# A change to a kernel

A Trainium2 kernel in raw Bass. Each change is traced through the code before it is run; then its result is given, and at the end why.

## The inputs

From the reference program:

~~~python
kernel_name = 'mk_seq_preln_d2_jaxref_r8_9a6016'
~~~

The reference program's inputs, by name, type and shape:

~~~text
L0_attn_x: float32 [16, 256, 128]
L0_attn_Wq: float32 [8, 8]
L0_attn_Wk: float32 [8, 8]
L0_attn_Wv: float32 [8, 8]
L0_attn_Wu: float32 [128, 128]
L0_attn_bu: float32 [128]
L0_ffn_gate_weight: float32 [8, 128]
L0_ffn_w1: float32 [8, 512, 128]
L0_ffn_b1: float32 [8, 512]
L0_ffn_w2: float32 [8, 128, 512]
L0_ffn_b2: float32 [8, 128]
L1_attn_Wq: float32 [128, 128]
L1_attn_Wk: float32 [128, 128]
L1_attn_Wv: float32 [128, 128]
L1_attn_Wproj: float32 [128, 128]
L1_attn_alpha_raw: float32 [16]
L1_attn_beta_raw: float32 [16]
L1_ffn_w_gate: float32 [352, 128]
L1_ffn_w_up: float32 [352, 128]
L1_ffn_w_down: float32 [128, 352]
~~~

## The kernel

This version passes the check below. Parts that the changes do not touch are left out, as marked.

~~~python
from contextlib import ExitStack
import numpy as np
import concourse.bass as bass
from concourse import mybir
F32 = mybir.dt.float32
F32R = mybir.dt.float32r
BF16 = mybir.dt.bfloat16
I32 = mybir.dt.int32
ALU = mybir.AluOpType
ACT = mybir.ActivationFunctionType
AX = mybir.AxisListType
P = 128
B, T, D = 16, 256, 128
TOK = B * T
NT = TOK // P
H = 16
DH = D // H
# ... lines 18 to 21 left out
E, HID = 8, 512
CH = HID // P
NCH = E * CH
KTH = 4 * 128 * 6
INTER = 352
BLK = 16
LNCH = 4
LNT = NT // LNCH
C_ID, C_HM, C_MS, C_MT, C_ONES, C_SAME, C_COL, C_HMT, C_SEL, C_END = 0, 128, 144, 272, 400, 528, 656, 672, 800, 800 + E * P
# ... lines 31 to 56 left out
class Tally:
    def __init__(self, engine, sem):
        self.engine, self.sem, self.n, self.loop, self.per = engine, sem, 0, None, 0
# ... lines 60 to 66 left out
    def step(self, instruction):
        self.done(instruction)
        self.wait()
    def enter(self, i, per):
        self.loop, self.per, self.start = i, per, self.n
    def leave(self, times):
        assert self.n - self.start == self.per, (self.n - self.start, self.per)
        self.n, self.loop = self.start + times * self.per, None
def build(nc, t, stages=9):
    ctx = ExitStack()
    with ctx:
        def sb(name, shape, dt=F32):
            return ctx.enter_context(nc.sbuf_tensor(name, shape, dt))
        bank = [ctx.enter_context(nc.psum_tensor(f"bank{i}", [P, 512], F32)) for i in range(8)]
        const = sb("const", [P, C_END])
        ident = const[:, C_ID:C_ID + P]
# ... lines 83 to 87 left out
        def stage(name):
            s = ExitStack()
            return s, (lambda n, shape, dt=F32: s.enter_context(nc.sbuf_tensor(f"{name}_{n}", shape, dt))), \
                (lambda n: s.enter_context(nc.semaphore(f"{name}_{n}")))
        def layernorm(name, quantize=None):
            s, sbl, sem = stage(name)
            with s:
                xc = sbl("xc", [P, 2, LNT, D])
                sq = sbl("sq", [P, 2, LNT, D])
                centred, squared, summed, rooted = sem("centred"), sem("squared"), sem("summed"), sem("rooted")
                normed, turned, stored, chain = sem("normed"), sem("turned"), sem("stored"), sem("chain")
                with nc.Block() as block:
                    @block.vector
                    def _(dve):
                        v = Tally(dve, chain)
                        def centre(c):
# ... lines 104 to 107 left out
                            dve.tensor_tensor(xc[:, c % 2], tiles, mean.unsqueeze(2).broadcast_to((P, LNT, D)),
                                              ALU.add).then_inc(centred, 1)
                        def scale(c):
                            dve.wait_ge(squared, c + 1)
                            dve.tensor_reduce(stat[:, 1, c * LNT:(c + 1) * LNT], sq[:, c % 2], AX.X,
                                              ALU.add).then_inc(summed, 1)
# ... lines 114 to 120 left out
                            else:
                                v.step(scaled)
                                quantize(dve, v, sq[:, c % 2].rearrange("p k d -> p (k d)"), LNT * D).then_inc(normed, 1)
# ... lines 124 to 131 left out
                    def _(act):
                        def square(c):
                            act.wait_ge(centred, c + 1)
                            if c >= 2:
                                act.wait_ge(turned, c - 1)
                            act.activation(sq[:, c % 2], xc[:, c % 2], ACT.Square).then_inc(squared, 1)
                        def root(c):
                            act.wait_ge(summed, c + 1)
                            act.activation(stat[:, 2, c * LNT:(c + 1) * LNT], stat[:, 1, c * LNT:(c + 1) * LNT],
                                           ACT.Sqrt, bias=col(EPSC), scale=1.0 / D).then_inc(rooted, 1)
                        def store(c):
                            act.wait_ge(turned, c + 1)
                            for k in range(2):
                                at = (c * LNT + 4 * k) * P
                                act.activation(xnT[:, at:at + 512], bank[(2 * c + k) % 4][:, :],
                                               ACT.Identity).then_inc(stored, 1)
# ... lines 148 to 154 left out
                    def _(pe):
                        for c in range(LNCH):
                            pe.wait_ge(normed, c + 1)
                            if c >= 2:
                                pe.wait_ge(stored, 2 * (c - 1))
                            for k in range(LNT):
                                last = pe.transpose(bank[(2 * c + k // 4) % 4][:, (k % 4) * P:(k % 4 + 1) * P],
                                                    sq[:, c % 2, k, :], ident)
                            last.then_inc(turned, 1)
        def loads(engine, sem, pairs):
            for dst, src in pairs:
                engine.dma_start(dst, src).then_inc(sem, 16)
            engine.wait_ge(sem, 16 * len(pairs))
        def end():
            s, _, sem = stage("end")
            with s:
                written = sem("written")
                with nc.Block() as block:
                    @block.sync
                    def _(sp):
                        out = t["out"].rearrange("b (u p) d -> p (b u) d", p=P)
                        for c in range(LNCH):
# ... lines 177 to 182 stand in the diff
            wrep = sba("wrep", [DH, 3, H, DH])
            wcol = sba("wcol", [P, 3, DH])
            wqk = sba("wqk", [P, 2, G, P])
            wv = sba("wv", [P, P])
            wu = sba("wu", [P, P])
            wuT = sba("wuT", [P, P])
            bu = sba("bu", [1, P])
# ... lines 190 to 192 left out
            s_in, s_pe, s_dve = sem("in"), sem("prep_pe"), sem("prep_dve")
            with nc.Block() as block:
                @block.sync
                def _(sp):
                    xt = t["L0_attn_x"].rearrange("b (u p) d -> p (b u) d", p=P)
                    pairs = [(const[:, :], t["const"])]
                    pairs += [(wsmall[:, k, :], t[n]) for k, n in
# ... lines 200 to 206 stand in the diff
                    v = Tally(dve, s_dve)
                    dve.wait_ge(s_in, n_in)
                    v.done(dve.tensor_copy(wrep[:, :, :, :], wsmall[:, :, :].unsqueeze(2).broadcast_to((DH, 3, H, DH))))
                    v.done(dve.tensor_copy(maskS[:, :, :], const[:, C_MS:C_MS + P].unsqueeze(1).broadcast_to((P, 2, P))))
                    v.done(dve.tensor_copy(maskT[:, :, :], const[:, C_MT:C_MT + P].unsqueeze(1).broadcast_to((P, 2, P))))
                    v.done(dve.tensor_copy(identb[:, :], ident))
                    v.done(dve.memset(wqk[:, :, :, :], 0.0))
# ... lines 214 to 216 left out
                    for k in range(2):
                        for h in range(H):
                            g, r = h // R, h % R
                            out = wqk[:, k, g, 32 * r:32 * r + 24].rearrange("p (n o) -> p n o", n=3)
                            src = wcol[:, k, :].unsqueeze(1).broadcast_to((P, 3, DH))
# ... lines 222 to 227 left out
                def _(pe):
                    pe.wait_ge(s_in, n_in)
                    pe.wait_ge(s_dve, 1)
                    for k in range(3):
                        pe.matmul(bank[0][:, k * DH:(k + 1) * DH], wrep[:, k, :, :], const[0:DH, C_ID:C_ID + DH],
                                  start=True, stop=True)
                    pe.transpose(bank[1][:, 0:P], wu[:, :], ident).then_inc(s_pe, 1)
# ... lines 235 to 249 left out
            (v_full, vt_ready, vt_full, va_ready, qk_full, part, qk_ready, s_full, max_done, m_ready, mt_full, qm_ready,
             st_full, p_ready, p_used, u_ready, ut_full, yn_ready, yt_full, ynT_ready, out_full, x_done, zero, chain) = (
                sem(n) for n in ("v_full vt_ready vt_full va_ready qk_full part qk_ready s_full max_done m_ready "
# ... lines 253 to 260 left out
            def after(engine, signal, count):
                if not isinstance(count, int) or count > 0:
                    engine.wait_ge(signal, count)
            with nc.Block() as block:
                @block.tensor
                def _(pe):
# ... lines 267 to 338 left out
                    def phase(b, par, _=None):
                        first, final = isinstance(b, int) and b == 0, isinstance(b, int) and b > 0
# ... lines 341 to 405 left out
                def _(act):
# ... lines 407 to 415 left out
                    def split(n, g):
                        act.wait_ge(qk_full, n + 1)
                        after(act, qk_ready, n - 1)
                        act.activation(tmp[:, g % 2, 0, :], bank[1][:, 0:T], ACT.Identity, scale=col(QSGN))
                        act.activation(tmp[:, g % 2, 1, :], bank[1][:, T:2 * T], ACT.Identity, bias=col(KBIAS),
                                       scale=col(KSGN)).then_inc(part, 1)
                    def store_outputs(b, half):
# ... lines 423 to 425 left out
                        act.activation(usb[:, 2 * half:2 * half + 2, :].rearrange("p g t -> p (g t)"),
                                       bank[6 + half][:, :], ACT.Identity).then_inc(u_ready, 1)
                    def phase(b, par, _=None):
                        first, final = isinstance(b, int) and b == 0, isinstance(b, int) and b > 0
# ... lines 430 to 454 left out
                def _(dve):
                    v = Tally(dve, chain)
                    def join(n, par, g):
                        dve.wait_ge(part, n + 1)
                        after(dve, st_full, (n - 7) * R)
                        dve.scalar_tensor_tensor(out=qs[:, par, g, :], in0=bank[1][:, 0:T], scalar=col(QKEEP),
                                                 in1=tmp[:, g % 2, 0, :].bitcast(F32), op0=ALU.mult, op1=ALU.add)
                        dve.scalar_tensor_tensor(out=ks[:, par, g, :], in0=bank[1][:, T:2 * T], scalar=col(KKEEP),
                                                 in1=tmp[:, g % 2, 1, :].bitcast(F32), op0=ALU.mult,
                                                 op1=ALU.add).then_inc(qk_ready, 1)
# ... lines 465 to 468 left out
                    def columns(n, g):
# ... lines 470 to 475 left out
                        dve.tensor_tensor(m4[:, :, :, 25], mx[:, 1:3, heads], mh[:, :, heads].bitcast(F32),
                                          ALU.subtract).then_inc(m_ready, 1)
                    def with_max(n, par, g):
                        dve.wait_ge(mt_full, n + 1)
                        after(dve, st_full, (n - 1) * R)
                        dve.tensor_tensor(qm[:, g % 2, :], bank[0][:, 0:T], qs[:, par, g, :].bitcast(F32),
                                          ALU.add).then_inc(qm_ready, 1)
                    def divide(b, u):
# ... lines 484 to 486 left out
                        dve.tensor_tensor(yn[:, u, :, :], ut[:, :, 0:DH],
                                          rden[:, u, :].unsqueeze(2).broadcast_to((P, H, DH)),
                                          ALU.mult).then_inc(yn_ready, 1)
# ... lines 490 to 492 left out
                    def add(b):
                        dve.wait_ge(out_full, b + 1)
                        xt = x[:, bass.ts(b, 2), :]
                        dve.tensor_tensor(xt, bank[1][:, 0:2 * D].rearrange("p (u d) -> p u d", u=2), xt,
                                          ALU.add).then_inc(x_done, 1)
                    def phase(b, par, loop=None):
                        first, final = isinstance(b, int) and b == 0, isinstance(b, int) and b > 0
                        if loop is not None:
                            v.enter(loop, 2 * (2 * G + 2))
                        for g in range(G):
# ... lines 503 to 506 left out
                            for r in range(R):
                                if not (final and g >= 2):
                                    maxima(n + 2, (g + 2) % G, r)
                                if r == 0 and g == 2 and not first:
                                    divide(b - 1, 1)
                                elif r == 0 and g == 3 and not first:
                                    store_y(b - 1)
                                elif r == 1:
                                    if g == 1 and not first:
# ... lines 516 to 523 stand in the diff
                    dve.memset(mcols[:, :, :, :], 0.0).then_inc(zero, 1)
                    for k in range(2):
                        dve.memset(bank[6 + k][:, :], 0.0).then_inc(zero, 1)
                    for g in range(G):
                        join(g, 0, g)
                    for r in range(R):
                        maxima(0, 0, r)
# ... lines 531 to 536 left out
                    with dve.Fori(0, (B - 2) // 2) as i:
                        phase(i * 2 + 1, 1, i)
                        phase(i * 2 + 2, 0)
                        v.leave((B - 2) // 2)
                    phase(B - 1, 1)
                    for u in range(2):
                        divide(B - 1, u)
# ... lines 544 to 555 stand in the diff
            xh = sbf("xh", [P, TOK], F32R)
# ... lines 557 to 626 stand in the diff
                count = sbg("count", [P, 3])
                unitf = sbg("unitf", [P, 3])
                uniti = sbg("uniti", [P, 3], I32)
                flip = sbg("flip", [P, 1], I32)
                key = sbg("key", [P, 1], I32)
                cand = sbg("cand", [P, 3], I32)
                passed = sbg("passed", [P, 3])
# ... lines 634 to 636 left out
                l_full, xh_ready, counted, summed, g_ready, gt_full, gt_stored, chain = (
                    semg(n) for n in "l_full xh_ready counted summed g_ready gt_full gt_stored chain".split())
                with nc.Block() as block:
# ... lines 640 to 662 left out
                    def _(act):
                        for c in range(LNCH):
                            part = slice(c * LNT * P, (c + 1) * LNT * P)
                            act.activation(xh[:, part], xnT[:, part], ACT.Identity).then_inc(xh_ready, 1)
                        for k in range(NT // 4):
                            act.wait_ge(gt_full, k + 1)
                            act.activation(gT[:, k * 512:(k + 1) * 512], bank[2 + k % 4][0:2 * E, :],
                                           ACT.Identity).then_inc(gt_stored, 1)
                    @block.vector
                    def _(dve):
                        v = Tally(dve, chain)
                        dve.wait_ge(l_full, 1)
                        v.step(dve.tensor_copy(logits[:, :], bank[0][:, 0:NT * E]))
                        v.done(dve.memset(key[:, :], 0))
                        for j in range(3):
# ... lines 678 to 697 stand in the diff
                            dve.wait_ge(summed, i + 2)
                            v.step(dve.tensor_scalar(passed[:, :], bank[1][:, 0:3], KTH - 0.5, None, ALU.is_le,
                                                     ALU.add, accum_out=times[:, :]))
                            v.step(dve.tensor_scalar(more[:, :], times[:, :], unitf[:, 0:1], 4.0, ALU.mult, ALU.mult))
                            v.step(dve.tensor_tensor(key[:, :], key[:, :], more[:, :], ALU.bitwise_or))
# ... lines 703 to 709 stand in the diff
                        v.step(dve.tensor_tensor(key[:, :], key[:, :], more[:, :], ALU.bitwise_or))
                        v.step(dve.tensor_tensor(cand[:, 0:1], key[:, :], flip[:, :], ALU.bitwise_xor))
                        v.step(dve.scalar_tensor_tensor(out=gate[:, :], in0=logits[:, :], scalar=cand[:, 0:1].bitcast(F32),
                                                        in1=logits[:, :], op0=ALU.is_ge, op1=ALU.mult))
                        v.step(dve.tensor_copy(gh[:, :], gate[:, :]))
                        g3 = gate[:, :].rearrange("p (t e) -> p t e", e=E)
                        h3 = gh[:, :].rearrange("p (t e) -> p t e", e=E).bitcast(F32)
                        dve.tensor_copy(parts[:, :, 0:E], h3)
                        dve.tensor_tensor(parts[:, :, E:2 * E], g3, h3, ALU.subtract).then_inc(g_ready, 1)
                        for c in range(LNCH):
                            part = slice(c * LNT * P, (c + 1) * LNT * P)
# ... lines 721 to 806 stand in the diff
        with s:
            TB = 16
            SUB = 4
            NS = TB // SUB
            NB = 512
            NQ = NB // SUB
            wn = sbt("wn", [P, 4, D])
# ... lines 814 to 819 left out
            w_in, turned, stored, rates_full, sig, chain = (
                sem(n) for n in "w_in turned stored rates_full sig chain".split())
            with nc.Block() as block:
                @block.sync
                def _(sp):
                    loads(sp, w_in, [(wn[:, k, :], t["L1_attn_" + n]) for k, n in enumerate(("Wq", "Wk", "Wv", "Wproj"))]
                          + [(raw[:, k:k + 1], t[f"L1_attn_{n}_raw"].rearrange("(h a) -> h a", a=1))
                             for k, n in enumerate(("alpha", "beta"))])
                @block.tensor
                def _(pe):
                    pe.wait_ge(w_in, 16 * 6)
                    for k in range(4):
                        last = pe.transpose(bank[4][:, k * P:(k + 1) * P], wn[:, k, :], ident)
                    last.then_inc(turned, 1)
                    pe.matmul(bank[5][:, 0:2], const[0:H, C_HMT:C_HMT + P], raw[:, :], start=True,
                              stop=True).then_inc(rates_full, 1)
                @block.scalar
                def _(act):
                    act.wait_ge(rates_full, 1)
                    act.activation(rates[:, :], bank[5][:, 0:2], ACT.Sigmoid).then_inc(sig, 1)
                @block.vector
                def _(dve):
# ... lines 842 to 845 left out
                    dve.wait_ge(turned, 1)
# ... lines 847 to 857 left out
            with sp_:
# ... lines 859 to 864 left out
                (k_full, k_sq, n_full, rooted, v_full, v_ready, q_full, q_ready, k_ready, pk_ready, pq_ready, pp_full,
                 g_ready, h_ready, tri_ready, tri_used, zero, chain) = (
                    sem(n) for n in ("k_full k_sq n_full rooted v_full v_ready q_full q_ready k_ready pk_ready "
                                     "pq_ready pp_full g_ready h_ready tri_ready tri_used zero chain2").split())
                NC = TOK // NB
                def after(engine, signal, count):
                    if count > 0:
                        engine.wait_ge(signal, count)
                def steps_of(a, c):
                    return a[:, c * NB:(c + 1) * NB].rearrange("p (n t) -> p t n", t=SUB)
                with nc.Block() as block:
# ... lines 876 to 906 left out
                    def _(act):
                        def store_products(c):
                            after(act, tri_used, c - 1)
                            g2 = gk[:, c % 2].rearrange("p k n -> p (k n)")
                            at = slice(c * NQ, (c + 1) * NQ)
# ... lines 912 to 967 left out
                    def _(pool):
                        pool.memset(tri[:, :, :, :, :], 0.0).then_inc(zero, 1)
                        pool.wait_ge(zero, 1)
                        def spread(c):
                            pool.wait_ge(tri_ready, c + 1)
                            nb = NB // T
                            for st, (lo, hi) in enumerate(ST):
                                last = pool.tensor_copy(
                                    tri[:, nb * c:nb * (c + 1), :, st:, st].rearrange("p b n t -> p t (b n)"),
                                    gk[:, c % 2, lo:hi, :])
                            last.then_inc(tri_used, 1)
# ... lines 979 to 1014 left out
            def blocks(engine, phase):
                with engine.Fori(0, (NBLK - 2) // 2) as i:
                    for k in range(2):
                        phase(i * 2 + (k + 1), i * (2 * TB) + (k + 1) * TB, (k + 1) % 2)
            with nc.Block() as block:
                @block.tensor
                def _(pe):
                    def spread(n, t0):
# ... lines 1023 to 1051 left out
                    for k in range(NT // 4):
# ... lines 1053 to 1056 left out
                        for j in range(4):
                            at = (4 * k + j) * P
# ... lines 1059 to 1062 left out
                def _(act):
                    def evacuate(n, t0, par):
# ... lines 1065 to 1071 left out
                        for m in range(8):
# ... lines 1073 to 1078 left out
                            to = (kb if m < 4 else qb)[:, par].rearrange("p b t e -> p (b t) e")
# ... lines 1080 to 1189 left out
        s, sbq, sem = stage("fp4")
        with s:
# ... lines 1192 to 1202 left out
            def quantize(dve, v, data, n):
                nb = n // BLK
                blocks = data.rearrange("p (k c) -> p k c", c=BLK)
# ... lines 1206 to 1221 left out
            w_in, w_q, turned, stored, chain = (sem(n) for n in "w_in w_q turned stored chain".split())
            with nc.Block() as block:
                @block.sync
                def _(sp):
                    pairs = []
                    for k, n in enumerate(("gate", "up")):
                        w = t["L1_ffn_w_" + n]
                        pairs += [(wgn[0:m, k, j, :], w[at:at + m, :]) for j, (at, m) in enumerate(KC)]
                    loads(sp, w_in, pairs + [(wdn[:, :], t["L1_ffn_w_down"])])
# ... lines 1231 to 1246 left out
                def _(pe):
                    for k in range(2):
                        pe.wait_ge(w_q, k + 1)
                        for j, (at, m) in enumerate(KC):
                            last = pe.transpose(bank[k][:, at:at + m], wgn[0:m, k, j, :], ident[0:m, 0:m])
                        last.then_inc(turned, 1)
                    pe.wait_ge(w_q, 3)
                    for j, (at, m) in enumerate(KC):
                        last = pe.transpose(bank[2][0:m, j * D:(j + 1) * D], wdn[:, at:at + m], ident)
                    last.then_inc(turned, 1)
            layernorm("ln4", quantize)
            NB = 512
            NI = TOK // NB
# ... lines 1260 to 1262 left out
            hid = sbq("hid", [P, 2, 4, INTER])
# ... lines 1264 to 1266 left out
            def blocks(engine, phase):
                with engine.Fori(0, (NI - 2) // 2) as i:
                    for k in range(2):
                        phase(i * 2 + (k + 1), (k + 1) % 2)
            with nc.Block() as block:
                @block.tensor
                def _(pe):
# ... lines 1274 to 1300 left out
                    def phase(n, par):
                        expand(n + 1, 1 - par)
                        turn(n, par)
                        contract(n)
# ... lines 1305 to 1310 left out
                def _(act):
# ... lines 1312 to 1325 left out
                    def phase(n, par):
                        gates(n + 1)
                        store(n)
# ... lines 1329 to 1333 left out
                def _(pool):
                    def fetch(n, par):
                        if isinstance(n, int):
                            at = slice(n * NB, (n + 1) * NB)
                        else:
                            pool.wait_ge(gu_full, n * 4 - 4)
                            at = bass.ts(n, NB)
# ... lines 1341 to 1345 left out
                    def phase(n, par):
                        gate(n, par)
                        fetch(n + 1, 1 - par)
# ... lines 1349 to 1354 left out
                def _(dve):
# ... lines 1356 to 1359 left out
                    def add(n):
                        dve.wait_ge(d_full, n + 1)
                        xt = x[:, 4 * n:4 * n + 4, :] if isinstance(n, int) else x[:, bass.ts(n, 4), :]
                        dve.tensor_tensor(xt, bank[7][:, :].rearrange("p (u d) -> p u d", u=4), xt,
                                          ALU.add).then_inc(x_done, 1)
# ... lines 1365 to 1377 left out
                def _(sp):
                    out = t["out"].rearrange("b (u p) d -> p (b u) d", p=P)
                    with sp.Fori(0, NI) as i:
                        sp.wait_ge(x_done, i + 1)
                        sp.dma_start(out[:, bass.ts(i, 4), :], x[:, bass.ts(i, 4), :]).then_inc(written, 16)
                    sp.wait_ge(written, 16 * NI)
# ... lines 1384 to 1398 left out
~~~

## The check

Each version is built for the chip and then run in the instruction-level simulator with its race detector on. The run must end, and the outputs must be finite and agree with the reference within bounds. A version can fail by a data race, a semaphore race, a deadlock, NaN or inf, wrong values, a read of memory that it has not written, or a refusal by the build. The simulator fills memory that was never written with NaN and refuses most reads of bytes that still belong to an earlier tile.

## Change 1, to the kernel above

~~~diff
--- before.py
+++ after.py
@@ -177,6 +177,13 @@
                             sp.dma_start(out[:, c * LNT:(c + 1) * LNT, :],
                                          x[:, c * LNT:(c + 1) * LNT, :]).then_inc(written, 16)
                         sp.wait_ge(written, 16 * LNCH)
+        sw, sbw, semw = stage("ffnw")
+        w1n = sbw("w1n", [P, NCH, D])
+        w2n = sbw("w2n", [P, E, HID])
+        b1n = sbw("b1n", [NCH, P])
+        b2n = sbw("b2n", [E, D])
+        gwn = sbw("gwn", [E, D])
+        w_in = semw("w_in")
         s, sba, sem = stage("att")
         with s:
             wsmall = sba("wsmall", [DH, 3, DH])
@@ -200,7 +207,13 @@
                               enumerate(("L0_attn_Wq", "L0_attn_Wk", "L0_attn_Wv"))]
                     pairs += [(wu[:, :], t["L0_attn_Wu"]), (bu[:, :], t["L0_attn_bu"].rearrange("(a d) -> a d", a=1))]
                     pairs += [(x[:, c * LNT:(c + 1) * LNT, :], xt[:, c * LNT:(c + 1) * LNT, :]) for c in range(LNCH)]
-                    loads(sp, s_in, pairs)
+                    for dst, src in pairs:
+                        sp.dma_start(dst, src).then_inc(s_in, 16)
+                    for dst, src in ((b1n[:, :], t["L0_ffn_b1"].rearrange("e (c p) -> (e c) p", p=P)),
+                                     (b2n[:, :], t["L0_ffn_b2"]), (gwn[:, :], t["L0_ffn_gate_weight"]),
+                                     (w1n[:, :, :], t["L0_ffn_w1"].rearrange("e (c p) d -> p (e c) d", p=P)),
+                                     (w2n[:, :, :], t["L0_ffn_w2"].rearrange("e d h -> d e h"))):
+                        sp.dma_start(dst, src).then_inc(w_in, 16)
                 n_in = 16 * (6 + LNCH)
                 @block.vector
                 def _(dve):
@@ -516,8 +529,8 @@
                                         divide(b - 1, 0)
                                     if more:
                                         with_max(n + 1, par if g < G - 1 else 1 - par, (g + 1) % G)
-                            if not final:
-                                join(n + 4, 1 - par, g)
+                                elif r == 2 and not final:
+                                    join(n + 4, 1 - par, g)
                             if g == 3 and not first:
                                 add(b - 1)
                     dve.memset(va[:, :, :, :, DH:DH + 1], 1.0).then_inc(zero, 1)
@@ -544,12 +557,14 @@
                     store_y(B - 1)
                     add(B - 1)
         if stages < 2:
+            sw.close()
             return end()
         s, sbf, sem = stage("ffn")
         with s:
             w1h = sbf("w1h", [P, NCH, P], F32R)
             w1l = sbf("w1l", [P, NCH, P], F32R)
-            w2T = sbf("w2T", [P, NCH, D])
+            w2h = sbf("w2h", [P, NCH, D], F32R)
+            w2l = sbf("w2l", [P, NCH, D], F32R)
             b1T = sbf("b1T", [P, NCH])
             b2T = sbf("b2T", [P, E])
             gwT = sbf("gwT", [P, E])
@@ -557,70 +572,53 @@
             xl = sbf("xl", [P, TOK], F32R)
             gT = sbf("gT", [2 * E, TOK], F32R)
             selr = sbf("selr", [2 * E, E * P], F32R)
-            w_in, turned, high, stored = sem("w_in"), sem("turned"), sem("high"), sem("stored")
-            sw, sbw, _ = stage("ffnw")
-            with sw:
-                w1n = sbw("w1n", [P, NCH, D])
-                w2n = sbw("w2n", [P, E, HID])
-                b1n = sbw("b1n", [NCH, P])
-                b2n = sbw("b2n", [E, D])
-                gwn = sbw("gwn", [E, D])
-                with nc.Block() as block:
-                    @block.sync
-                    def _(sp):
-                        loads(sp, w_in, [
-                            (b1n[:, :], t["L0_ffn_b1"].rearrange("e (c p) -> (e c) p", p=P)),
-                            (b2n[:, :], t["L0_ffn_b2"]), (gwn[:, :], t["L0_ffn_gate_weight"]),
-                            (w1n[:, :, :], t["L0_ffn_w1"].rearrange("e (c p) d -> p (e c) d", p=P)),
-                            (w2n[:, :, :], t["L0_ffn_w2"].rearrange("e d h -> d e h"))])
-                    @block.tensor
-                    def _(pe):
-                        pe.wait_ge(w_in, 16 * 5)
-                        for n in range(NCH // 2 + 1):
-                            if n >= 4:
-                                pe.wait_ge(stored, n - 3)
-                            out = bank[n % 4]
-                            if n < NCH // 4:
-                                for k in range(4):
-                                    last = pe.transpose(out[:, k * P:(k + 1) * P], w1n[:, 4 * n + k, :], ident)
-                            elif n < NCH // 2:
-                                e = n - NCH // 4
-                                for k in range(4):
-                                    last = pe.transpose(out[:, k * P:(k + 1) * P], w2n[:, e, k * P:(k + 1) * P], ident)
-                            else:
-                                pe.transpose(out[:, 0:NCH], b1n[:, :], ident[0:NCH, 0:NCH])
-                                pe.transpose(out[:, NCH:NCH + E], b2n[:, :], ident[0:E, 0:E])
-                                last = pe.transpose(out[:, NCH + E:NCH + 2 * E], gwn[:, :], ident[0:E, 0:E])
-                            last.then_inc(turned, 1)
-                    @block.scalar
-                    def _(act):
-                        for n in range(NCH // 4):
-                            act.wait_ge(turned, n + 1)
-                            act.activation(w1h[:, 4 * n:4 * n + 4, :], bank[n % 4][:, :], ACT.Identity).then_inc(high, 1)
-                    @block.vector
-                    def _(dve):
-                        dve.tensor_copy(selr[:, :], const[0:2 * E, C_SEL:C_SEL + E * P])
-                        for n in range(NCH // 2):
-                            if n < NCH // 4:
-                                dve.wait_ge(high, n + 1)
-                                dve.tensor_tensor(w1l[:, 4 * n:4 * n + 4, :].rearrange("p a b -> p (a b)"), bank[n % 4][:, :],
-                                                  w1h[:, 4 * n:4 * n + 4, :].rearrange("p a b -> p (a b)").bitcast(F32),
-                                                  ALU.subtract).then_inc(stored, 1)
-                            else:
-                                e = n - NCH // 4
-                                dve.wait_ge(turned, n + 1)
-                                dve.tensor_copy(w2T[:, 4 * e:4 * e + 4, :].rearrange("p a b -> p (a b)"),
-                                                bank[n % 4][:, :]).then_inc(stored, 1)
-                        dve.wait_ge(turned, NCH // 2 + 1)
-                        out = bank[(NCH // 2) % 4]
-                        dve.tensor_copy(b1T[:, :], out[:, 0:NCH])
-                        dve.tensor_copy(b2T[:, :], out[:, NCH:NCH + E])
-                        dve.tensor_copy(gwT[:, :], out[:, NCH + E:NCH + 2 * E]).then_inc(stored, 1)
+            turned, high, stored = sem("turned"), sem("high"), sem("stored")
+            with nc.Block() as block:
+                @block.tensor
+                def _(pe):
+                    pe.wait_ge(w_in, 16 * 5)
+                    for n in range(NCH // 2 + 1):
+                        if n >= 4:
+                            pe.wait_ge(stored, n - 3)
+                        out = bank[n % 4]
+                        if n < NCH // 4:
+                            for k in range(4):
+                                last = pe.transpose(out[:, k * P:(k + 1) * P], w1n[:, 4 * n + k, :], ident)
+                        elif n < NCH // 2:
+                            e = n - NCH // 4
+                            for k in range(4):
+                                last = pe.transpose(out[:, k * P:(k + 1) * P], w2n[:, e, k * P:(k + 1) * P], ident)
+                        else:
+                            pe.transpose(out[:, 0:NCH], b1n[:, :], ident[0:NCH, 0:NCH])
+                            pe.transpose(out[:, NCH:NCH + E], b2n[:, :], ident[0:E, 0:E])
+                            last = pe.transpose(out[:, NCH + E:NCH + 2 * E], gwn[:, :], ident[0:E, 0:E])
+                        last.then_inc(turned, 1)
+                def parts(n):
+                    hi, lo = (w1h, w1l) if n < NCH // 4 else (w2h, w2l)
+                    at = 4 * (n % (NCH // 4))
+                    return [w[:, at:at + 4, :].rearrange("p a b -> p (a b)") for w in (hi, lo)]
+                @block.scalar
+                def _(act):
+                    for n in range(NCH // 2):
+                        act.wait_ge(turned, n + 1)
+                        act.activation(parts(n)[0], bank[n % 4][:, :], ACT.Identity).then_inc(high, 1)
+                @block.vector
+                def _(dve):
+                    dve.tensor_copy(selr[:, :], const[0:2 * E, C_SEL:C_SEL + E * P])
+                    for n in range(NCH // 2):
+                        hi, lo = parts(n)
+                        dve.wait_ge(high, n + 1)
+                        dve.tensor_tensor(lo, bank[n % 4][:, :], hi.bitcast(F32), ALU.subtract).then_inc(stored, 1)
+                    dve.wait_ge(turned, NCH // 2 + 1)
+                    out = bank[(NCH // 2) % 4]
+                    dve.tensor_copy(b1T[:, :], out[:, 0:NCH])
+                    dve.tensor_copy(b2T[:, :], out[:, NCH:NCH + E])
+                    dve.tensor_copy(gwT[:, :], out[:, NCH + E:NCH + 2 * E]).then_inc(stored, 1)
             layernorm("ln2")
             sg, sbg, semg = stage("gate")
             with sg:
                 logits = sbg("logits", [P, NT * E])
-                below = sbg("below", [P, NT * E])
+                below = sbg("below", [P, 3, NT * E])
                 gate = sbg("gate", [P, NT * E])
                 parts = sbg("parts", [P, NT, 2 * E])
                 gh = sbg("gh", [P, NT * E], F32R)
@@ -678,20 +676,18 @@
                             v.done(dve.memset(unitf[:, j:j + 1], (j + 1) * 2.0 ** 29))
                             v.done(dve.memset(uniti[:, j:j + 1], (j + 1) * 2 ** 29))
                         v.done(dve.memset(one[:, :], 1))
-                        dve.tensor_scalar(below[:, :], logits[:, :], 0.0, None, ALU.is_lt, ALU.add,
+                        dve.tensor_scalar(below[:, 0], logits[:, :], 0.0, None, ALU.is_lt, ALU.add,
                                           accum_out=count[:, 0:1]).then_inc(counted, 1)
                         dve.wait_ge(summed, 1)
                         v.step(dve.tensor_scalar(flip[:, :], bank[1][:, 0:1], KTH - 0.5, -1.0, ALU.is_gt, ALU.mult))
                         with dve.Fori(0, 15) as i:
-                            v.enter(i, 8)
+                            v.enter(i, 6)
                             v.step(dve.scalar_tensor_tensor(out=cand[:, :], in0=uniti[:, :], scalar=key[:, 0:1],
                                                             in1=flip[:, 0:1].broadcast_to((P, 3)),
                                                             op0=ALU.bitwise_or, op1=ALU.bitwise_xor))
                             for j in range(3):
-                                last = dve.tensor_scalar(below[:, :], logits[:, :], cand[:, j:j + 1].bitcast(F32), None,
+                                last = dve.tensor_scalar(below[:, j], logits[:, :], cand[:, j:j + 1].bitcast(F32), None,
                                                          ALU.is_lt, ALU.add, accum_out=count[:, j:j + 1])
-                                if j < 2:
-                                    v.step(last)
                             last.then_inc(counted, 1)
                             v.step(dve.tensor_scalar(unitf[:, :], unitf[:, :], 0.25, None, ALU.mult))
                             v.done(dve.tensor_copy(uniti[:, :], unitf[:, :]))
@@ -703,7 +699,7 @@
                             v.leave(15)
                         v.step(dve.scalar_tensor_tensor(out=cand[:, 0:1], in0=one[:, :], scalar=key[:, 0:1],
                                                         in1=flip[:, :], op0=ALU.bitwise_or, op1=ALU.bitwise_xor))
-                        dve.tensor_scalar(below[:, :], logits[:, :], cand[:, 0:1].bitcast(F32), None, ALU.is_lt,
+                        dve.tensor_scalar(below[:, 0], logits[:, :], cand[:, 0:1].bitcast(F32), None, ALU.is_lt,
                                           ALU.add, accum_out=count[:, 0:1]).then_inc(counted, 1)
                         dve.wait_ge(summed, 17)
                         v.step(dve.tensor_scalar(more[:, :], bank[1][:, 0:1], KTH - 0.5, 1.0, ALU.is_le, ALU.mult))
@@ -721,86 +717,139 @@
                             dve.wait_ge(xh_ready, c + 1)
                             dve.tensor_tensor(xl[:, part], xnT[:, part], xh[:, part].bitcast(F32), ALU.subtract)
             NB = 512
-            hid = sbf("hid", [P, 4, NB])
-            gs = sbf("gs", [P, 2, NB])
-            gated = sbf("gated", [P, 2, NB])
-            acc = sbf("acc", [P, NB])
-            h_full, h_ready, h_used, g_full, gs_ready, y_used, acc_done, a_full, x_added, chain = (
-                sem(n) for n in "h_full h_ready h_used g_full gs_ready y_used acc_done a_full x_added chain".split())
+            NI = TOK // NB
+            LAG = 3
+            hh = sbf("hh", [P, 4, NB], F32R)
+            hl = sbf("hl", [P, 4, NB], F32R)
+            hid, gs, gated = (w1n[:, at:at + 4 * n, :].rearrange("p (n a) d -> p n (a d)", n=n)
+                              for at, n in ((0, 4), (16, 2), (24, 2)))
+            acc = w2n[:, 0, :]
+            spare = sbf("spare", [P, 6])
+            FREE_H, FREE_Y, FREE_G, FREE_A, FREE_X = 4, 2, 1, 1, 1
+            h_full, hid_ready, hh_ready, hl_ready, h_used, g_full, gs_ready, y_full, y_used, acc_done, a_full, x_added, chain = (
+                sem(n) for n in ("h_full hid_ready hh_ready hl_ready h_used g_full gs_ready y_full y_used acc_done "
+                                 "a_full x_added chain").split())
+            def chunks(tb, final):
+                for n in range(LAG, NCH + (0 if final else LAG)):
+                    yield (tb, n) if n < NCH else (tb + 1, n - NCH)
+            def blocks(engine, phase, *rest):
+                with engine.Fori(0, NI - 1) as tb:
+                    phase(tb, False, *rest)
+                phase(NI - 1, True, *rest)
             with nc.Block() as block:
                 @block.tensor
                 def _(pe):
-                    with pe.Fori(0, TOK // NB) as tb:
+                    def hidden(tb, n):
                         xhs, xls = xh[:, bass.ts(tb, NB)], xl[:, bass.ts(tb, NB)]
-                        gts = gT[:, bass.ts(tb, NB)]
-                        def hidden(n):
-                            pe.wait_ge(h_ready, tb * NCH + max(n - 3, 0))
-                            out = bank[n % 4][:, :]
-                            pe.matmul(out, w1h[:, n, :], xhs, start=True, stop=False)
-                            pe.matmul(out, w1l[:, n, :], xhs, start=False, stop=False)
-                            pe.matmul(out, w1h[:, n, :], xls, start=False, stop=True).then_inc(h_full, 1)
-                        def down(n):
-                            e, c = n // CH, n % CH
-                            pe.wait_ge(h_ready, tb * NCH + n + 1)
-                            if c == 0:
-                                pe.wait_ge(y_used, tb * E + max(e - 1, 0))
-                            pe.matmul(bank[4 + e % 2][:, :], w2T[:, n, :], hid[:, n % 4, :], start=(c == 0),
-                                             stop=(c == CH - 1)).then_inc(h_used, 1)
-                        def spread(e):
-                            pe.matmul(bank[6][:, :], selr[:, e * P:(e + 1) * P], gts, start=True,
+                        if n % CH == 0:
+                            pe.wait_ge(gs_ready, tb * E + (n // CH + 1))
+                        pe.wait_ge(hid_ready, tb * NCH + (n + 1))
+                        out = bank[n % 4][:, :]
+                        pe.matmul(out, w1h[:, n, :], xhs, start=True, stop=False)
+                        pe.matmul(out, w1l[:, n, :], xhs, start=False, stop=False)
+                        pe.matmul(out, w1h[:, n, :], xls, start=False, stop=True).then_inc(h_full, 1)
+                        if n % CH == 0:
+                            e = n // CH
+                            pe.matmul(bank[6][:, :], selr[:, e * P:(e + 1) * P], gT[:, bass.ts(tb, NB)], start=True,
                                       stop=True).then_inc(g_full, 1)
-                        for n in range(NCH):
-                            if n % CH == 0:
-                                pe.wait_ge(gs_ready, tb * E + n // CH)
-                            hidden(n)
-                            if n % CH == 0:
-                                spread(n // CH)
-                            if n >= 2:
-                                down(n - 2)
-                        down(NCH - 2)
-                        down(NCH - 1)
+                    def down(tb, n):
+                        e, c = n // CH, n % CH
+                        pe.wait_ge(hl_ready, tb * NCH + (n + 1 + FREE_H))
+                        if c == 0:
+                            pe.wait_ge(y_used, tb * E + (e + 1))
+                        out = bank[4 + e % 2][:, :]
+                        pe.matmul(out, w2h[:, n, :], hh[:, n % 4, :], start=(c == 0), stop=False)
+                        pe.matmul(out, w2l[:, n, :], hh[:, n % 4, :], start=False, stop=False)
+                        pe.matmul(out, w2h[:, n, :], hl[:, n % 4, :], start=False, stop=(c == CH - 1)).then_inc(h_used, 1)
+                    def phase(tb, final):
+                        for k, (b, n) in enumerate(chunks(tb, final)):
+                            hidden(b, n)
+                            down(tb, k)
+                        if final:
+                            for n in range(NCH - LAG, NCH):
+                                down(tb, n)
                         pe.wait_ge(acc_done, tb + 1)
-                        pe.wait_ge(x_added, tb)
+                        pe.wait_ge(x_added, tb + 1)
                         for k in range(4):
                             last = pe.transpose(bank[7][:, k * P:(k + 1) * P], acc[:, k * P:(k + 1) * P], ident)
                         last.then_inc(a_full, 1)
+                    for n in range(LAG):
+                        hidden(0, n)
+                    blocks(pe, phase)
                 @block.scalar
                 def _(act):
-                    with act.Fori(0, TOK // NB) as tb:
-                        for n in range(NCH):
-                            act.wait_ge(h_full, tb * NCH + n + 1)
-                            act.wait_ge(h_used, tb * NCH + max(n - 3, 0))
-                            act.activation(hid[:, n % 4, :], bank[n % 4][:, :], ACT.Gelu_apprx_tanh,
-                                           bias=b1T[:, n:n + 1]).then_inc(h_ready, 1)
-                            if n % CH == 0:
-                                e = n // CH
-                                act.wait_ge(g_full, tb * E + e + 1)
-                                act.wait_ge(y_used, tb * E + max(e - 1, 0))
-                                act.activation(gs[:, e % 2, :], bank[6][:, :], ACT.Identity).then_inc(gs_ready, 1)
+                    def gelu(tb, n):
+                        act.wait_ge(h_full, tb * NCH + (n + 1))
+                        act.wait_ge(hl_ready, tb * NCH + (n + 1))
+                        act.activation(hid[:, n % 4, :], bank[n % 4][:, :], ACT.Gelu_apprx_tanh,
+                                       bias=b1T[:, n:n + 1]).then_inc(hid_ready, 1)
+                        if n % CH == 0:
+                            e = n // CH
+                            act.wait_ge(g_full, tb * E + (e + 1))
+                            act.wait_ge(y_used, tb * E + (e + 1))
+                            act.activation(gs[:, e % 2, :], bank[6][:, :], ACT.Identity).then_inc(gs_ready, 1)
+                    def high(tb, n):
+                        act.wait_ge(hid_ready, tb * NCH + (n + 1 + FREE_H))
+                        act.wait_ge(h_used, tb * NCH + (n + 1))
+                        act.activation(hh[:, n % 4, :], hid[:, n % 4, :], ACT.Identity).then_inc(hh_ready, 1)
+                    def phase(tb, final):
+                        for b, n in chunks(tb, final):
+                            gelu(b, n)
+                            high(b, n)
+                    for n in range(LAG):
+                        gelu(0, n)
+                        high(0, n)
+                    blocks(act, phase)
                 @block.vector
                 def _(dve):
                     v = Tally(dve, chain)
-                    with dve.Fori(0, TOK // NB) as tb:
-                        v.enter(tb, E - 2)
-                        dve.wait_ge(a_full, tb)
-                        for e in range(E):
-                            dve.wait_ge(h_used, tb * NCH + (e + 1) * CH)
-                            dve.wait_ge(gs_ready, tb * E + e + 1)
-                            to = acc[:, :] if e == 0 else gated[:, e % 2, :]
-                            dve.scalar_tensor_tensor(out=to, in0=bank[4 + e % 2][:, :], scalar=b2T[:, e:e + 1],
-                                                     in1=gs[:, e % 2, :], op0=ALU.add, op1=ALU.mult).then_inc(y_used, 1)
-                            if e >= 1:
-                                dve.wait_ge(y_used, tb * E + e + 1)
-                                add = dve.tensor_tensor(acc[:, :], acc[:, :], gated[:, e % 2, :], ALU.add)
-                                if e == E - 1:
-                                    add.then_inc(acc_done, 1)
-                                else:
-                                    v.step(add)
-                        dve.wait_ge(a_full, tb + 1)
+                    def low(tb, n):
+                        dve.wait_ge(hh_ready, tb * NCH + (n + 1))
+                        dve.tensor_tensor(hl[:, n % 4, :], hid[:, n % 4, :], hh[:, n % 4, :].bitcast(F32),
+                                          ALU.subtract).then_inc(hl_ready, 1)
+                    def combine(tb, e):
+                        if e == 0:
+                            dve.wait_ge(a_full, tb + 1)
+                        dve.wait_ge(h_used, tb * NCH + ((e + 1) * CH + FREE_H))
+                        dve.wait_ge(gs_ready, tb * E + (e + 1 + FREE_G))
+                        to = acc[:, :] if e == 0 else gated[:, e % 2, :]
+                        dve.scalar_tensor_tensor(out=to, in0=bank[4 + e % 2][:, :], scalar=b2T[:, e:e + 1],
+                                                 in1=gs[:, e % 2, :], op0=ALU.add, op1=ALU.mult).then_inc(y_used, 1)
+                        if e >= 1:
+                            dve.wait_ge(y_used, tb * E + (e + 1 + FREE_Y))
+                            add = dve.tensor_tensor(acc[:, :], acc[:, :], gated[:, e % 2, :], ALU.add)
+                            if e == E - 1:
+                                add.then_inc(acc_done, 1)
+                            else:
+                                v.step(add)
+                    def add(tb):
+                        dve.wait_ge(a_full, tb + (1 + FREE_A))
                         xt = x[:, bass.ts(tb, 4), :]
                         dve.tensor_tensor(xt, bank[7][:, :].rearrange("p (u d) -> p u d", u=4), xt,
                                           ALU.add).then_inc(x_added, 1)
-                        v.leave(TOK // NB)
+                    def phase(tb, final):
+                        for k, (b, n) in enumerate(chunks(tb, final)):
+                            if k == NCH - 1:
+                                combine(tb, E - 1)
+                                add(tb)
+                            elif k % CH == CH - 1:
+                                combine(tb, k // CH)
+                            low(b, n)
+                        if final:
+                            combine(tb, E - 1)
+                            add(tb)
+                    dve.memset(acc[:, :], 0.0).then_inc(hid_ready, FREE_H)
+                    for k, (signal, free) in enumerate(((hl_ready, FREE_H), (h_used, FREE_H), (gs_ready, FREE_G),
+                                                        (y_used, FREE_Y), (a_full, FREE_A), (x_added, FREE_X))):
+                        dve.memset(spare[:, k:k + 1], 0.0).then_inc(signal, free)
+                    for n in range(LAG):
+                        low(0, n)
+                    with dve.Fori(0, NI - 1) as tb:
+                        v.enter(tb, E - 2)
+                        phase(tb, False)
+                        v.leave(NI - 1)
+                    phase(NI - 1, True)
+        sw.close()
         if stages < 3:
             return end()
         s, sbt, sem = stage("delta")
~~~

### Trace

1. Hunks in order.
 - `ffnw` buffers (`w1n`, `w2n`, `b1n`, `b2n`, `gwn`) and semaphore `w_in` are opened before stage `att`.
 - The attention prep `sync` block drops `loads` and issues ten DMAs on `s_in`, then five on `w_in`.
 - `join(n + 4, ...)` moves from after the `r` loop to `r == 2`.
 - `sw.close()` is added on the early return. `w2T` becomes `w2h`/`w2l` (F32R).
 - The weight block loses its own loads and splits all 16 groups through `parts(n)`, with banks 0-3 and semaphores `turned`, `high`, `stored`.
 - `below` becomes `[P, 3, NT*E]`, two steps go, and `v.enter(i, 8)` becomes 6.
 - The FFN main loop is rewritten with LAG 3, buffers `hh`, `hl`, views `hid`, `gs`, `gated`, `acc`, banks 0-7 and primed semaphores.

2. Prefetch. `n_in = 16 * (6 + LNCH)` = 160. The pairs are const 1, small 3, wu/bu 2, x 4, so ten DMAs give 160. PE and DVE each wait for `n_in`, so dropping SP's wait leaves the full-count waits of the consumers. `w_in` takes 5*16 = 80 and PE waits `16 * 5` before its first transpose. The buffers stay open until the last `sw.close()`, so nothing else is placed under a DMA in flight. The stages also close last-in first-out: att, then ffn, then ffnw.

3. Moved join. With H=16 and four groups, R=4, so `r == 2` exists and each join occurs once. It waits `part >= n+5` and `st_full >= (n-3)*R`, the same conditions as before. It still precedes `add(b-1)` on bank 1. Could it deadlock, because `maxima(n+2, ., 3)` now follows it? That needs PE or ACT to hold the n+4 projection behind this fourth maximum. The PE and ACT orders are left out. `maxima` of r=0..2 are already issued, so S for r=3 has its earlier buffers released. The unseen order remains a risk.

4. Weight block. For n=0, PE fills bank 0, ACT writes `w1h[0:4]`, and DVE waits `high >= 1` and writes `w1l`. For n=4, PE waits `stored >= 1`, so both readers of bank 0 are done. For n=8, `at = 4*(8 % 8) = 0` and the target is `w2h`. For n=15, `at` is 28. For n=16, PE waits `stored >= 13`, which is group 12 on bank 0. `parts` is later rebound to a tensor, but only after this block.

5. Gate search. Three compares write `below[:, 0..2]` and `count[:, 0..2]`, all disjoint. Only the last carries `counted`. VectorE is strict FIFO, per the Trainium skill's PSUM page, and each compare reads `cand`, which was stepped. No compare reads an earlier result. Steps per trip were 8, minus 2 gives 6. The next trip's writes come after `summed`, hence after this trip's `counted`.

6. Space in the FFN. w1h/w1l/w2h/w2l 65536, xh/xl 32768, gT 16384, selr 4096, small 192, hh/hl 16384, spare 24: 135384. The ffnw buffers are 16384+16384+1536 = 34304. The outer ones are const 7296, and x and xnT 32768 if they are fp32 over TOK, plus stat 512. The total is 210264 against about 208 KiB. During `ln2`, xc+sq is 16384 in place of hh/hl, nearly the same. The remaining bytes, about 2,500, must hold the unseen outer tensors and padding, which look small. Attention grows by 33.5 KiB and its total cannot be formed.

7. Views. `w1n[:, 0:16]` with n=4 gives [P,4,512], and 16:24 and 24:32 give [P,2,512]. `w2n[:, 0, :]` is [P,512]. Their old readers are PE transposes in an earlier Block, and that PE waited for the DMAs. All four views are disjoint.

8. Priming. `hid_ready`, `hl_ready`, `h_used` get 4, `y_used` 2, and `gs_ready`, `a_full`, `x_added` 1, all from DVE. Can another engine's increment meet an early wait first?
 - PE `hidden(0,0)` needs `hid_ready >= 1`, while `gelu(0,0)` needs `h_full`, hence the memset.
 - `down(0,0)` needs `hl_ready >= 5`, behind `high(0,0)`, which needs `h_used >= 1`.
 - `gs` needs `g_full`, issued after PE's `gs_ready >= 1`. The first PE `a_full` comes after `acc_done`.
 Every second producer follows the priming. An increment of 4 or 2 from a memset is unusual: the Trainium skill says compute semaphores go by 1, though no stated refusal follows.

9. Ring reuse, n=4. `hidden` waits `hid_ready >= 5`, so gelu(0) has read bank 0. `gelu` waits `hl_ready >= 5`, so low(0) has read hid slot 0; high(0) came before low(0). `high` waits `hid_ready >= 9` (gelu(4) done) and `h_used >= 5` (down(0) done). `low(4)` waits `hh_ready >= 5`, which carries down(0), so hl slot 0 is free. `down(4)` waits `hl_ready >= 9`, which is low(4).

10. Expert side. `down` at e=2, c=0 waits `y_used >= 3`, so combine(0) released bank 4. `gs(2)` waits the same. `hidden(4)` waits `gs_ready >= 2`, so gs(0) left bank 6 before spread(1). `combine(e)` waits `gs_ready >= e+2` and its own `y_used >= e+3` before the add. Adds e=1..6 step: six, equal to E-2.

11. Trip boundary, tb=0. Chunks n=3..34 give hidden(1,0..2) at k=29..31. `down(0,31)` needs low(0,31), issued at DVE k=28. At k=31 DVE runs combine 7, which needs `h_used >= 36`, then add waits `a_full >= 2`. PE needs only gelu(0,30) for hidden(1,2) and gs(0,7) for hidden(1,0). gs(0,7) needs combine(5), at DVE k=23. No cycle forms. `combine(1,0)` finds `a_full >= 2`, so acc was transposed. Bank 7 is guarded by `x_added >= tb+1`.

12. Last block. Chunks 3..31 give k=0..28. PE adds downs 29..31, DVE combines at k=3..27, then does e=7 and the add. `acc_done` reaches 8 and PE waits 8. All counts match.

13. Operands. `w2h`, `w2l`, `hh`, `hl` are all F32R and written by ACT or DVE as F32R. Each product writes 512 fp32 columns, one bank. The group starts with `start=(c == 0)` on the first product only and stops on the last. Three products keep the precision.

14. Weighing. No fault was found. The remaining doubts are the space margin, the increments above 1 and the moved join against unseen orders. The riskiest new access is `low` writing `hl[:, n % 4]` without its own wait on `h_used`. It is closed by `act.wait_ge(h_used, tb * NCH + (n + 1))` before `hh_ready`. The forecast is a pass.

Verdict before the run: it passes the check (chance of passing: 79 in 100).

### Result

The version passed the check.

## Why change 1 passed

A near version was refused by the build:

~~~text
AssertionError: ran out of SBUF while allocating tensor ffn_hl (dt.float32r[128, 4, 512]); need 8192B, have 2592B (base=226752, top=229344)
  line 1450, in kernel: build(nc, t)
  line 723, in build: hl = sbf("hl", [P, 4, NB], F32R)
  line 90, in <lambda>: return s, (lambda n, shape, dt=F32: s.enter_context(nc.sbuf_tensor(f"{name}_{n}", shape, dt))), \
~~~

From that version to this one (the hunks that bear on the fault; 7 others are left out):

~~~diff
--- before.py
+++ after.py
@@ -719,11 +720,10 @@
             NI = TOK // NB
             LAG = 3
-            hid = sbf("hid", [P, 4, NB])
             hh = sbf("hh", [P, 4, NB], F32R)
             hl = sbf("hl", [P, 4, NB], F32R)
-            gs = sbf("gs", [P, 2, NB])
-            gated = sbf("gated", [P, 2, NB])
-            acc = sbf("acc", [P, NB])
-            spare = sbf("spare", [P, 1])
+            hid, gs, gated = (w1n[:, at:at + 4 * n, :].rearrange("p (n a) d -> p n (a d)", n=n)
+                              for at, n in ((0, 4), (16, 2), (24, 2)))
+            acc = w2n[:, 0, :]
+            spare = sbf("spare", [P, 6])
             FREE_H, FREE_Y, FREE_G, FREE_A, FREE_X = 4, 2, 1, 1, 1
             h_full, hid_ready, hh_ready, hl_ready, h_used, g_full, gs_ready, y_full, y_used, acc_done, a_full, x_added, chain = (
~~~

The tightest place is SBUF space in the `ffn` stage. The near version stopped at `ffn_hl`: 8192 bytes needed, 2592 free (base 226752, top 229344). It had already allocated `hid = sbf("hid", [P, 4, NB])`, 8192 bytes, and `gs`, `gated` and `acc` would have added 10240 more.

This version makes `hid, gs, gated` views of `w1n` and `acc = w2n[:, 0, :]`. By subtraction, the base before `hl` falls to 218560 and after it is again 226752. Then `spare`, 24 bytes before padding, fits in 2592.

The views are safe because the old contents are dead. The weight `Block` transposes `w1n` and `w2n` after `pe.wait_ge(w_in, 16 * 5)`, and DVE ends there on `dve.wait_ge(turned, NCH // 2 + 1)`. The views cover 0:16, 16:24 and 24:32 of `w1n` and do not overlap. `sw.close()` comes after the last use.

The deciding rule is the capacity stated by the message. The other differing lines (the columns of `spare`, and the 7 hunks left out) have no run of their own, because the build stopped first.

The trace in hindsight. The forecast was right. Steps 6 and 7 decided it: the sum of 210264 bytes and the disjoint views of dead weights. Recounted, about 212,800 - 210264 leaves about 2,500. The message's base plus `spare` is 226776, which is 16512 above the trace's sum; that is likely the 16384 bytes of DMA scratch plus 128 of unseen tensors and padding. The counts in steps 8 to 12 agree with the code, including `hl_ready >= 5` for gelu(4) and `gs_ready >= 9` for hidden(1,0). Step 3 rested on left-out PE and ACT orders and a left-out group count, and step 6 on unseen outer tensors. The pass settles, for the checker, the space margin, the moved `join` and the priming increments of 4 and 2; on a chip they are not run.

To carry over. When a prefetch keeps weight buffers allocated into a stage that adds high and low operand buffers, add up that stage in bytes. Where new buffers are made views of the weights, check that the last reader of the old bytes is ordered before the first write, that the views are disjoint, and that the close comes after the last use.
